# A change to a kernel

A Trainium2 kernel in Tile for eight cores. Each change is traced through the code before it is run; then its result is given, and at the end why.

## The inputs

From the reference program:

~~~python
kernel_name = 'mk_conv_preact_d1_conv_nchw128_15c5c1'
_drawn_inputs = setup_float32
def setup_float32(seed: int = 0):
    np.random.seed(seed)
    _w = jnp.asarray
    def _rec_inputs():
        import jax
        import jax.numpy as jnp
        _gk = jax.random.key(0)
        x = -9.26e-05 + 0.9999 * jax.random.normal(jax.random.fold_in(_gk, 1), (128, 128, 48, 48), jnp.float32)
        return x
    x = _rec_inputs()
    def _L0_conv_setup():
        import jax, jax.numpy as jnp
        import numpy as np
        B, H, W = (128, 48, 48)
        CEN_IN, CEN_OUT, DIR_IN, DIR_OUT, CEN_K, DIR_K = (32, 32, 24, 24, 3, 5)
        C_IN = CEN_IN + 4 * DIR_IN
        def _dwconv(x, k):
            C = x.shape[1]
            return jax.lax.conv_general_dilated(x, k[:, None], window_strides=(1, 1), padding='SAME', dimension_numbers=('NCHW', 'OIHW', 'NCHW'), feature_group_count=C)
        key = jax.random.key(0)
        ks = jax.random.split(key, 8)
        s = 0.1
        return {'x': jax.random.normal(ks[0], (B, C_IN, H, W), dtype=jnp.float32), 'cen_tensor': jax.random.normal(ks[1], (CEN_IN, CEN_K, CEN_K), dtype=jnp.float32) * s, 'dir_tensor': jax.random.normal(ks[2], (DIR_IN, DIR_K), dtype=jnp.float32) * s, 'cen2cen': jax.random.normal(ks[3], (CEN_OUT, CEN_IN), dtype=jnp.float32) * s, 'par2cen': jax.random.normal(ks[4], (CEN_OUT, DIR_IN), dtype=jnp.float32) * s, 'dia2cen': jax.random.normal(ks[5], (CEN_OUT, DIR_IN), dtype=jnp.float32) * s, 'cen2dir': jax.random.normal(ks[6], (DIR_OUT, CEN_IN), dtype=jnp.float32) * s, 'dir2dir': jax.random.normal(ks[7], (DIR_OUT, DIR_IN), dtype=jnp.float32) * s}
    _L0_conv_all = _L0_conv_setup()
    _L0_conv_in = {k: v for k, v in _L0_conv_all.items() if k in ('cen_tensor', 'dir_tensor', 'cen2cen', 'par2cen', 'dia2cen', 'cen2dir', 'dir2dir', )}
    del _L0_conv_all
    return {
        "x": x,
        "L0_conv_cen_tensor": _L0_conv_in["cen_tensor"],
        "L0_conv_dir_tensor": _L0_conv_in["dir_tensor"],
        "L0_conv_cen2cen": _L0_conv_in["cen2cen"],
        "L0_conv_par2cen": _L0_conv_in["par2cen"],
        "L0_conv_dia2cen": _L0_conv_in["dia2cen"],
        "L0_conv_cen2dir": _L0_conv_in["cen2dir"],
        "L0_conv_dir2dir": _L0_conv_in["dir2dir"],
    }
def setup_float32(seed=0):
    import zlib
    import numpy as np
    out = dict(_drawn_inputs(seed))
    spreads = {}
    factors = {}
    for name, (base, spread) in spreads.items():
        noise = np.random.default_rng([zlib.crc32(name.encode()), seed]).standard_normal(out[name].shape)
        drawn = base * np.exp(spread * noise) if base else spread * noise
        out[name] = jnp.asarray(drawn.astype(out[name].dtype))
    for name, factor in factors.items():
        out[name] = (out[name] * factor).astype(out[name].dtype)
    return out
def setup_inputs():
    return {k: jnp.asarray(v).astype(jnp.bfloat16) for k, v in setup_float32(0).items()}
~~~

## The kernel

This version passes the check below.

~~~python
import numpy as np
from concourse import mybir
import concourse.bass as bass
from concourse.expressions import smin, smax
from concourse.libnrt import PhysicalAddress, logical_to_physical_core_id, get_dma_mask_from_physical
bf = mybir.dt.bfloat16
f32 = mybir.dt.float32
ET = mybir.EngineType
AF = mybir.ActivationFunctionType
OP = mybir.AluOpType
HW = 2304
NSLOT = 21
OWN = 4
NBUF = 4
def input_shard_spec():
    return {}
def taps():
    c = [(dy, dx) for dy in (-1, 0, 1) for dx in (-1, 0, 1)]
    c.sort(key=lambda t: t != (0, 0))
    lst = [(0, (t[0] + 1) * 3 + t[1] + 1, t[0], t[1]) for t in c]
    dirs = {2: lambda k: (0, k - 2), 3: lambda k: (k - 2, 0), 4: lambda k: (k - 2, k - 2), 1: lambda k: (k - 2, 2 - k)}
    for seg in (2, 3, 4, 1):
        for k in (0, 1, 3, 4, 2):
            lst.append((seg, k) + dirs[seg](k))
    return lst
TAPS = taps()
NT = len(TAPS)
PER = 2 * NT
SEG_C0 = (0, 96, 32, 56, 80)
def slot_first(s):
    return 1 if s == 0 else 9 + 7 * (s - 1) if s < OWN else 30 + 6 * (s - OWN) - 1
def skipped(s):
    return 8 if s == 0 or s == NSLOT - 1 else 4 + s % 4
def image_of(s, pid):
    if s == NSLOT - 1:
        return {1: 0, 2: 126, 3: 127}[pid]
    return slot_first(s) + pid - (1 if pid > skipped(s) else 0)
def entries(s):
    return [c for c in range(1, 8) if not (c == skipped(s) or (s == NSLOT - 1 and c > 3))]
def local(ch):
    return ch if ch < 32 else ch - 96 if ch >= 104 else (ch - 32) % 24
def seg_of(ch):
    return 0 if ch < 32 else (2, 3, 4, 1)[(ch - 32) // 24]
def kernel(tc, ins, outs):
    nc = tc.nc
    x = ins["x"]
    out = outs[0]
    ov = out.rearrange("b c h w -> b c (h w)")
    W = {k.replace("L0_conv_", ""): v for k, v in ins.items()}
    pid = nc.sync.partition_id()
    e = np.zeros((32, 8, 128), np.float32)
    for k in range(32):
        e[k, 0, k] = 1
    for j in range(4):
        for k in range(24):
            e[k, 1, 32 + 24 * j + k] = 1
            e[k, 2 + j, 32 + 24 * j + k] = 1
    for q in range(4):
        for k in range(32):
            e[k, 6, 32 * q + k] = 1
            if k < 24:
                e[k, 7, 32 * q + 8 + k] = 1
    consts = nc.inline_tensor(e.astype(mybir.dt.np(bf)))
    fc = np.zeros((128, 128 + 10 + 5), np.float32)
    for ch in range(128):
        for m in range(128):
            if local(ch) // 4 == (m % 32) // 4:
                fc[ch, m] = 0.25
        fc[ch, 128 + 2 * seg_of(ch): 130 + 2 * seg_of(ch)] = 1.0
    for p in range(128):
        l = p % 32
        for s in range(5):
            pad = (s == 1 and l < 8) or (s >= 2 and l >= 24)
            fc[p, 138 + s] = 1.0 if pad else 1e-5
    fcd = nc.inline_tensor(fc)
    with tc.sbuf_pool(name="one", bufs=1) as one, tc.sbuf_pool(name="op", bufs=5) as opool, \
            tc.sbuf_pool(name="sm", bufs=3) as sm, tc.sbuf_pool(name="rv", bufs=3) as rvp, \
            tc.psum_pool(name="cv", bufs=7) as cvp, tc.psum_pool(name="sp", bufs=1) as spp:
        cst = one.tile([32, 8, 128], bf, name="cst")
        fct = one.tile([128, 143], f32, name="fct")
        z = one.tile([32, 7, 4, 32], bf, name="z")
        zt = one.tile([32, 14], bf, name="zt")
        tapv = one.tile([128, 19], f32, name="tapv")
        at = [one.tile([128, 128], bf, name=f"at{s}") for s in range(5)]
        wt = [one.tile([128, 128], bf, name=f"wt{t}") for t in range(NT)]
        raws = [one.tile([128, 5, 16, 48], bf, name=f"raw{k}") for k in range(NBUF)]
        ress = [one.tile([128, HW], bf, name=f"res{k}") for k in range(NBUF)]
        dummy = one.tile([128, 1], f32, name="dummy")
        def image_ap(i):
            if i == NSLOT - 1:
                idx = smin(smax(126 * pid - 126, 0), 127)
            else:
                sk = skipped(i)
                idx = pid + slot_first(i)
                if sk < 8:
                    idx = idx - smin(smax(pid - sk, 0), 1)
            return x[bass.ds(idx, 1)]
        def load(i):
            raw, res = raws[i % NBUF], ress[i % NBUF]
            b = image_ap(i)
            cond = None if i < OWN else (pid > 0)
            if i == 0:
                for h in range(2):
                    src = bass.AP(b.tensor, b.offset + 1152 * h, [[HW, 128], [1, 1152]])
                    nc.sync.dma_start(out=res[:, 1152 * h:1152 * h + 1152], in_=src)
            else:
                nc.sync.dma_start(out=res[:], in_=b.rearrange("b c h w -> (b c) (h w)"), cond=cond)
            if i < NSLOT - 1:
                for s in (0, 2, 3, 4, 1):
                    src = bass.AP(b.tensor, b.offset + (SEG_C0[s] * HW - 96), [[576, 4], [HW, 32], [1, 768]])
                    dst = raw[:, s].rearrange("p a b -> p (a b)")
                    nc.sync.dma_start(out=dst, in_=src, cond=cond)
                return
            for s0, ns, c0, cs in ((0, 2, 0, 96), (2, 3, 32, 24)):
                for q in range(4):
                    r0, r1 = max(12 * q - 2, 0), min(12 * q + 14, 48)
                    l0 = r0 - (12 * q - 2)
                    n = (r1 - r0) * 48
                    src = bass.AP(b.tensor, b.offset + (c0 * HW + r0 * 48), [[HW, 32], [cs * HW, ns], [1, n]])
                    dst = raw[32 * q:32 * q + 32, s0:s0 + ns, l0:l0 + r1 - r0, :].rearrange("p s a b -> p s (a b)")
                    nc.sync.dma_start(out=dst, in_=src, cond=cond)
        bns = {}
        def bn(i, k):
            if k == 0:
                bns[i] = sm.tile([128, 6, 6], f32, name="bn")
            nc.vector.bn_stats(out=bns[i][:, k], in_=ress[i % NBUF][:, 384 * k:384 * k + 384])
        def aggr(i):
            mv = sm.tile([128, 2], f32, name="mv")
            st = sm.tile([128, 5, 2], f32, name="st")
            nc.vector.bn_aggr(out=mv[:], in_=bns.pop(i)[:].rearrange("p a b -> p (a b)"))
            nc.vector.scalar_tensor_tensor(out=mv[:, 1:2], in0=mv[:, 0:1], scalar=mv[:, 0:1], in1=mv[:, 1:2], op0=OP.mult, op1=OP.add)
            nc.vector.tensor_tensor(out=st[:], in0=fct[:, 128:138].rearrange("p (a b) -> p a b", b=2),
                                    in1=mv[:].unsqueeze(1).broadcast_to([128, 5, 2]), op=OP.mult)
            return st
        def stats_mm(st):
            sp = spp.tile([128, 5, 2], f32, name="sp")
            nc.tensor.matmul(sp[:].rearrange("p a b -> p (a b)"), fct[:, 0:128], st[:].rearrange("p a b -> p (a b)"), start=True, stop=True)
            return sp
        def post1(sp):
            m2 = sm.tile([128, 5], f32, name="m2")
            sd = sm.tile([128, 5], f32, name="sd")
            mean = sm.tile([128, 5], f32, name="mean")
            nc.vector.tensor_copy(out=mean[:], in_=sp[:, :, 0])
            nc.vector.scalar_tensor_tensor(out=m2[:], in0=mean[:], scalar=-1.0, in1=mean[:], op0=OP.mult, op1=OP.mult)
            nc.vector.tensor_tensor(out=m2[:], in0=sp[:, :, 1], in1=m2[:], op=OP.add)
            nc.vector.scalar_tensor_tensor(out=m2[:], in0=m2[:], scalar=0.0, in1=fct[:, 138:143], op0=OP.max, op1=OP.add)
            nc.scalar.sqrt(out=sd[:], in_=m2[:])
            return mean, sd
        def post2(i, mean, sd, order):
            raw = raws[i % NBUF]
            rs = sm.tile([128, 5], f32, name="rs")
            nbias = sm.tile([128, 5], f32, name="nbias")
            nc.vector.reciprocal(out=rs[:], in_=sd[:])
            nc.vector.scalar_tensor_tensor(out=nbias[:], in0=mean[:], scalar=-1.0, in1=rs[:], op0=OP.mult, op1=OP.mult)
            for s, eng in order:
                v = raw[:, s].rearrange("p a b -> p (a b)")
                if eng == "v":
                    nc.vector.tensor_scalar(out=v, in0=v, scalar1=rs[:, s:s + 1], scalar2=nbias[:, s:s + 1], op0=OP.mult, op1=OP.add)
                else:
                    nc.scalar.activation(out=v, in_=v, func=AF.Identity, scale=rs[:, s:s + 1], bias=nbias[:, s:s + 1])
        def setup_dma():
            nc.vector.memset(z[:], 0.0)
            nc.vector.memset(zt[:], 0.0)
            nc.vector.memset(dummy[:], 1.0)
            nc.gpsimd.dma_start(out=cst[:], in_=consts[:])
            nc.gpsimd.dma_start(out=fct[:], in_=fcd[:])
            nc.scalar.dma_start(out=zt[:, 0:9], in_=W["cen_tensor"].rearrange("c a b -> c (a b)"))
            nc.scalar.dma_start(out=zt[0:24, 9:14], in_=W["dir_tensor"][:])
            for k, nm in enumerate(("cen2cen", "cen2dir", "par2cen", "dir2dir", "dia2cen")):
                o, n = W[nm].shape
                wb = W[nm][:]
                nc.scalar.dma_start(out=z[0:o, k, :, 0:n], in_=bass.AP(wb.tensor, wb.offset, [[n, o], [0, 4], [1, n]]))
            nc.gpsimd.tensor_copy(out=z[:, 5, :, 8:32], in_=z[:, 3, :, 0:24])
            nc.gpsimd.tensor_copy(out=z[:, 6, :, 8:32], in_=z[:, 4, :, 0:24])
            nc.scalar.sqrt(out=dummy[:], in_=dummy[:])
        def setup_w1():
            rep = lambda m: z[:, m].rearrange("p a b -> p (a b)")
            tp = spp.tile([128, 19], f32, name="sp")
            nc.tensor.matmul(tp[:, 0:14], cst[:, 6], zt[:], start=True, stop=True)
            nc.tensor.matmul(tp[:, 14:19], cst[:, 7], zt[:, 9:14], start=True, stop=True)
            nc.scalar.copy(out=tapv[:], in_=tp[:])
            comp = {0: ((0, 0), (1, 1)), 2: ((2, 0), (3, 2)), 3: ((2, 0), (3, 3)), 4: ((4, 0), (3, 4)), 1: ((6, 0), (5, 5))}
            for s in (0, 2, 3, 4, 1):
                ps = cvp.tile([128, 512], f32, name="cv")
                for n, (m, ei) in enumerate(comp[s]):
                    nc.tensor.matmul(ps[:, 0:128], rep(m), cst[:, ei], start=(n == 0), stop=(n == 1))
                nc.scalar.copy(out=at[s][:], in_=ps[:, 0:128])
        def tap_weights(eng, ts):
            for t in ts:
                s, k, dy, dx = TAPS[t]
                col = k if s == 0 else (14 + k if s == 1 else 9 + k)
                sc = tapv[:, col:col + 1]
                if eng == "a":
                    nc.scalar.activation(out=wt[t][:], in_=at[s][:], func=AF.Copy, scale=sc)
                else:
                    e = nc.vector if eng == "v" else nc.gpsimd
                    e.tensor_scalar(out=wt[t][:], in0=at[s][:], scalar1=sc, scalar2=None, op0=OP.mult)
        ps_of, o_of = {}, {}
        def step(q, g):
            i, r = divmod(g, PER)
            ch, t = divmod(r, NT)
            raw, res = raws[i % NBUF], ress[i % NBUF]
            if t == 0:
                ps_of[q] = cvp.tile([128, 512], f32, name="cv")
            ps = ps_of[q]
            s, k, dy, dx = TAPS[t]
            ra, rb = 12 * q + 6 * ch, 12 * q + 6 * ch + 6
            a = max(ra, -dy, 0) - ra
            b = min(rb, 48 - dy) - ra
            ca, cb = max(0, -dx), min(48, 48 - dx)
            pv = ps[:, 0:288].rearrange("p (a b) -> p a b", b=48)[:, a:b, ca:cb]
            l = 6 * ch + 2
            rv = raw[32 * q:32 * q + 32, s, l + a + dy:l + b + dy, ca + dx:cb + dx]
            nc.tensor.matmul(pv, wt[t][32 * q:32 * q + 32, :], rv, start=(t == 0), stop=(t == NT - 1))
            if t == NT - 1:
                sl = slice(ra * 48, rb * 48)
                if i == 0:
                    if (i, ch) not in o_of:
                        o_of[(i, ch)] = opool.tile([128, 4, 288], bf, name=f"oh{ch}", bufs=1)
                    ot = o_of[(i, ch)][:, q]
                else:
                    if i not in o_of:
                        o_of[i] = opool.tile([128, HW], bf, name="o")
                    ot = o_of[i][:, sl]
                nc.vector.tensor_tensor(out=ot, in0=ps[:, 0:288], in1=res[:, sl], op=OP.add)
        nround = [0]
        def issue_round(s, half=None):
            ents = entries(s)
            recv = rvp.tile([128, 6, HW], bf, name="recv")
            rflat = recv[:].rearrange("p a b -> p (a b)")
            wid = HW if half is None else HW // 2
            slot = lambda j, n=1: rflat[:, j * wid:(j + n) * wid]
            if half is not None:
                groups = [[1], [2, 3], [4, 5], [6, 7]]
            else:
                groups = [[c for c in ents if c < 4], [c for c in ents if c >= 4]]
            groups = [g for g in groups if g]
            par = nround[0] % 2
            nround[0] += 1
            with tc.collective(replica_groups=[list(range(8))], shared_outs=[recv[:]], sems=len(groups), stream=f"s{par}",
                               alternate_barrier_sems=True) as cc:
                for arm in tc.SwitchCoreId([ET.Pool, ET.SP], n=128):
                    r = arm.logical % 8
                    tgt = arm.logical - r
                    if r == 0:
                        if half is not None:
                            oh = ov[image_of(s, 0)].rearrange("c (q k n) -> c k q n", q=4, k=2)[:, half]
                            for q in range(4):
                                nc.sync.dma_start(out=oh[:, q], in_=o_of[(0, half)][:, q])
                        elif s < OWN:
                            nc.sync.dma_start(out=ov[image_of(s, 0)], in_=o_of[s][:])
                        cc.wait_entry_barrier(synchronizes=[])
                        for gi, g in enumerate(groups):
                            j0, n = ents.index(g[0]), len(g)
                            cc.wait_inc(cc.sems[gi], sum(16 if c < 4 else 8 for c in g), acquire=[slot(j0, n)])
                            imgs = [image_of(s, c) for c in g]
                            if half is not None:
                                for k in range(n):
                                    dst = ov[imgs[k]].rearrange("c (q k n) -> c k q n", q=4, k=2)[:, half]
                                    nc.sync.dma_start(out=dst, in_=slot(j0 + k).rearrange("p (q n) -> p q n", q=4))
                            elif imgs == list(range(imgs[0], imgs[0] + n)):
                                nc.sync.dma_start(out=ov[imgs[0]:imgs[0] + n].rearrange("b c f -> c b f"),
                                                  in_=slot(j0, n).rearrange("p (b f) -> p b f", b=n))
                            else:
                                for k in range(n):
                                    nc.sync.dma_start(out=ov[imgs[k]], in_=slot(j0 + k))
                    elif r in ents:
                        d = logical_to_physical_core_id(tgt, 0)
                        pa = PhysicalAddress.from_phys(d, 0)
                        m = get_dma_mask_from_physical(arm.pa.phys, d)
                        gi = [k for k, g in enumerate(groups) if r in g][0]
                        src = o_of[s][:] if half is None else o_of[(0, half)][:].rearrange("p a b -> p (a b)")
                        cc.remote_dma(slot(ents.index(r)), src, remote_sem=cc.sems[gi], pid=pa.pnc,
                                      routing_id=arm.pa.rid, dma_engine_mask=m)
                    else:
                        cc.wait_entry_barrier(synchronizes=[])
        STEADY = ((0, "v"), (2, "a"), (3, "a"), (4, "a"), (1, "a"))
        FIRST = ((0, "v"), (2, "a"), (3, "v"), (4, "a"), (1, "v"))
        N = NSLOT
        with tc.manual_schedule(engines={ET.PE, ET.DVE, ET.Activation}):
            load(0)
            setup_dma()
            load(1)
            load(2)
            setup_w1()
            for k in range(6):
                bn(0, k)
            st0 = aggr(0)
            tap_weights("a", range(12))
            tap_weights("p", range(20, NT))
            tap_weights("v", range(12, 16))
            m0, s0 = post1(stats_mm(st0))
            post2(0, m0, s0, FIRST)
            tap_weights("v", range(16, 20))
            for k in range(6):
                bn(1, k)
            st = aggr(1)
            for t in range(PER * N + 21):
                i, r = divmod(t, PER)
                if i < N:
                    if r == 22 and i + 3 < N:
                        load(i + 3)
                    if r in (29, 36, 43, 50, 51, 57) and i + 2 < N:
                        bn(i + 2, (29, 36, 43, 50, 51, 57).index(r))
                    if i + 1 < N:
                        if r == 7 and i > 0:
                            st = aggr(i + 1)
                        if r == (14 if i else 26):
                            ms = post1(stats_mm(st))
                        if r == (21 if i else 31):
                            post2(i + 1, *ms, STEADY if i else FIRST)
                for q in range(4):
                    g = t - 7 * q
                    if 0 <= g < PER * N:
                        step(q, g)
                if t == 49:
                    issue_round(0, 0)
                if r == 21 and i >= 1:
                    issue_round(i - 1, 1 if i == 1 else None)
            issue_round(N - 1)
~~~

## The check

Each version is built for the chip and then run in the instruction-level simulator with its race detector on. The run must end, and the outputs must be finite and agree with the reference within bounds. A version can fail by a data race, a semaphore race, a deadlock, NaN or inf, wrong values, a read of memory that it has not written, or a refusal by the build. The simulator fills memory that was never written with NaN and refuses most reads of bytes that still belong to an earlier tile. Tile gives a tile its slot at its first write; tiles of one tag take their slots in the order in which the code first writes them, while other ready work may be reordered; a deadlock over slots is found when the kernel is built.

## Change 1, to the kernel above

~~~diff
--- before.py
+++ after.py
@@ -10,8 +10,18 @@
 OP = mybir.AluOpType
 HW = 2304
 NSLOT = 21
-OWN = 4
+OWN = 3
 NBUF = 4
+STAG = 3
+EXCL = {0: ()}
+for _s in range(1, 20):
+    EXCL[_s] = (1,) if _s % 4 == 0 else (4 + (_s - _s // 4) % 4,)
+EXCL[20] = (5, 6, 7)
+ACTIVE = [[c for c in range(8) if c not in EXCL[s] and (c > 0 or s < OWN)] for s in range(NSLOT)]
+FIRST_IMG = [1]
+for _s in range(NSLOT - 2):
+    FIRST_IMG.append(FIRST_IMG[-1] + len(ACTIVE[_s]))
+assert FIRST_IMG[-1] + len(ACTIVE[NSLOT - 2]) == 125 and len(ACTIVE[NSLOT - 1]) == 4
 def input_shard_spec():
     return {}
 def taps():
@@ -27,16 +37,12 @@
 NT = len(TAPS)
 PER = 2 * NT
 SEG_C0 = (0, 96, 32, 56, 80)
-def slot_first(s):
-    return 1 if s == 0 else 9 + 7 * (s - 1) if s < OWN else 30 + 6 * (s - OWN) - 1
-def skipped(s):
-    return 8 if s == 0 or s == NSLOT - 1 else 4 + s % 4
-def image_of(s, pid):
+def image_of(s, core):
     if s == NSLOT - 1:
-        return {1: 0, 2: 126, 3: 127}[pid]
-    return slot_first(s) + pid - (1 if pid > skipped(s) else 0)
+        return {1: 0, 2: 125, 3: 126, 4: 127}[core]
+    return FIRST_IMG[s] + ACTIVE[s].index(core)
 def entries(s):
-    return [c for c in range(1, 8) if not (c == skipped(s) or (s == NSLOT - 1 and c > 3))]
+    return [c for c in ACTIVE[s] if c > 0]
 def local(ch):
     return ch if ch < 32 else ch - 96 if ch >= 104 else (ch - 32) % 24
 def seg_of(ch):
@@ -88,11 +94,10 @@
         dummy = one.tile([128, 1], f32, name="dummy")
         def image_ap(i):
             if i == NSLOT - 1:
-                idx = smin(smax(126 * pid - 126, 0), 127)
+                idx = smin(smin(smax(1000 * pid - 1000, 0), pid + 123), 127)
             else:
-                sk = skipped(i)
-                idx = pid + slot_first(i)
-                if sk < 8:
+                idx = pid + (FIRST_IMG[i] - (0 if i < OWN else 1))
+                for sk in EXCL[i]:
                     idx = idx - smin(smax(pid - sk, 0), 1)
             return x[bass.ds(idx, 1)]
         def load(i):
@@ -162,17 +167,17 @@
             nc.vector.memset(z[:], 0.0)
             nc.vector.memset(zt[:], 0.0)
             nc.vector.memset(dummy[:], 1.0)
-            nc.gpsimd.dma_start(out=cst[:], in_=consts[:])
-            nc.gpsimd.dma_start(out=fct[:], in_=fcd[:])
             nc.scalar.dma_start(out=zt[:, 0:9], in_=W["cen_tensor"].rearrange("c a b -> c (a b)"))
             nc.scalar.dma_start(out=zt[0:24, 9:14], in_=W["dir_tensor"][:])
+            nc.gpsimd.dma_start(out=cst[:], in_=consts[:])
             for k, nm in enumerate(("cen2cen", "cen2dir", "par2cen", "dir2dir", "dia2cen")):
                 o, n = W[nm].shape
                 wb = W[nm][:]
-                nc.scalar.dma_start(out=z[0:o, k, :, 0:n], in_=bass.AP(wb.tensor, wb.offset, [[n, o], [0, 4], [1, n]]))
+                nc.gpsimd.dma_start(out=z[0:o, k, :, 0:n], in_=bass.AP(wb.tensor, wb.offset, [[n, o], [0, 4], [1, n]]))
+            nc.gpsimd.dma_start(out=fct[:], in_=fcd[:])
+            nc.scalar.sqrt(out=dummy[:], in_=dummy[:])
             nc.gpsimd.tensor_copy(out=z[:, 5, :, 8:32], in_=z[:, 3, :, 0:24])
             nc.gpsimd.tensor_copy(out=z[:, 6, :, 8:32], in_=z[:, 4, :, 0:24])
-            nc.scalar.sqrt(out=dummy[:], in_=dummy[:])
         def setup_w1():
             rep = lambda m: z[:, m].rearrange("p a b -> p (a b)")
             tp = spp.tile([128, 19], f32, name="sp")
@@ -232,6 +237,8 @@
             slot = lambda j, n=1: rflat[:, j * wid:(j + n) * wid]
             if half is not None:
                 groups = [[1], [2, 3], [4, 5], [6, 7]]
+            elif s < OWN:
+                groups = [[1], [2, 3], [c for c in ents if c >= 4]]
             else:
                 groups = [[c for c in ents if c < 4], [c for c in ents if c >= 4]]
             groups = [g for g in groups if g]
@@ -288,33 +295,35 @@
             st0 = aggr(0)
             tap_weights("a", range(12))
             tap_weights("p", range(20, NT))
-            tap_weights("v", range(12, 16))
+            nc.gpsimd.memset(ress[3][:], 0.0)
+            nc.gpsimd.memset(raws[3][:], 0.0)
+            tap_weights("v", range(12, 15))
             m0, s0 = post1(stats_mm(st0))
             post2(0, m0, s0, FIRST)
-            tap_weights("v", range(16, 20))
+            tap_weights("v", range(15, 20))
             for k in range(6):
                 bn(1, k)
-            st = aggr(1)
-            for t in range(PER * N + 21):
+            BN_AT = (38, 41, 44, 47, 50, 53)
+            for t in range(PER * N + 3 * STAG):
                 i, r = divmod(t, PER)
                 if i < N:
-                    if r == 22 and i + 3 < N:
+                    if r == 12 and i + 3 < N:
                         load(i + 3)
-                    if r in (29, 36, 43, 50, 51, 57) and i + 2 < N:
-                        bn(i + 2, (29, 36, 43, 50, 51, 57).index(r))
+                    if r in BN_AT and i + 2 < N:
+                        bn(i + 2, BN_AT.index(r))
                     if i + 1 < N:
-                        if r == 7 and i > 0:
+                        if r == (9 if i else 17):
                             st = aggr(i + 1)
-                        if r == (14 if i else 26):
+                        if r == (17 if i else 24):
                             ms = post1(stats_mm(st))
-                        if r == (21 if i else 31):
+                        if r == (25 if i else 27):
                             post2(i + 1, *ms, STEADY if i else FIRST)
                 for q in range(4):
-                    g = t - 7 * q
+                    g = t - STAG * q
                     if 0 <= g < PER * N:
                         step(q, g)
-                if t == 49:
+                if t == NT + 3 * STAG:
                     issue_round(0, 0)
-                if r == 21 and i >= 1:
+                if r == 10 and i >= 1:
                     issue_round(i - 1, 1 if i == 1 else None)
             issue_round(N - 1)
~~~

### Trace

1. Hunks in order.
- OWN 4→3. STAG, EXCL, ACTIVE and FIRST_IMG replace `slot_first`/`skipped`; `image_of` and `entries` follow them.
- `image_ap`: index expressions into `x`.
- `setup_dma`: five `z` loads move from `nc.scalar` to `nc.gpsimd`; `cst`, `fct` and the dummy sqrt move.
- `issue_round`: three groups for full rounds with s<3.
- Prologue: gpsimd memsets of `ress[3]`, `raws[3]`; DVE taps split at 15; `aggr(1)` moves into the loop.
- Loop: stagger 7→3; new trip numbers for load, bn, aggr, post1, post2 and rounds.

2. Image tables. EXCL[1]=(5,), [2]=(6,), [3]=(7,), [4]=(1,), [5]=(4,), and so on to [19]=(7,). Slot 0 has 8 active cores, slots 1 and 2 have 7 each, slots 3 to 19 have 6 each. FIRST_IMG[19] = 1+8+14+96 = 119, and 119+6 = 125. Slot 20 has [1,2,3,4] with images 0, 125, 126, 127. Both asserts hold and 128 images are covered once.

3. Does `image_ap` agree with `image_of`? Slot 0: pid+1 in both. Slot 1, core 6: 6+9-1 = 14, and ACTIVE index 5 gives 9+5 = 14. Slot 4 (core 1 excluded, FIRST_IMG 29): core 2 reads 2+28-1 = 29, index 0 gives 29. Slot 19, core 6: 6+118 = 124, index 5 gives 124. Slot 20: pid 1 gives min(0,124)=0; pid 2 gives min(1000,125)=125; pid 3 126; pid 4 127; pids 5 to 7 clamp to 127. They agree.

4. Bounds of the reads. Only slots below 20 start 96 elements before a channel; the smallest image there is 1, at slot 0, pid 0. The largest is slot 19, pid 7: 125, whose overrun of 96 elements stays inside `x`. Slot 20, which holds images 0 and 127, uses the exact row ranges. No access leaves the tensor.

5. With OWN=3, core 0 skips load(3), so who writes buffer 3 on core 0? Slots 0, 1, 2 fill buffers 0 to 2; buffer 3 would be unwritten when bn(3) reads `ress[3]` at t=58+38. The lines `nc.gpsimd.memset(ress[3][:], 0.0)` and `nc.gpsimd.memset(raws[3][:], 0.0)` cover both full tiles, come before load(3) at t=12, and the DMA on other cores is ordered after them by Tile's write tracking. SBUF is legal for GpSimd.

6. Can core 0's idle slots reach inf? Buffer 3: the statistics are zero, the variance becomes 1e-5 or 1.0, rs is at most about 316, and raw stays 0·rs+0. Buffers 0 to 2 keep images and are normalised again with rs near 1. The values stay finite, and no round sends them: ents never contains 0 and `elif s < OWN` keeps core 0's own store to slots 0 to 2.

7. `setup_dma`. The inputs are bf16 and `z` is bf16, so the move makes no cast. `z` is memset on DVE before the loads; `z[:, 5]` and `z[:, 6]` are copied after loads 3 and 4 in code order, and Tile derives those waits. The source repeats through step 0 and the destination names each element once. `fct` arrives last but its reader `aggr(0)` is later in code and waits on it. `dummy` is memset before the sqrt. Closed.

8. Taps: "a" writes 0 to 11, "p" 20 to 28, "v" 12 to 14 then 15 to 19. All 29 `wt` tiles are written before the loop.

9. Buffer reuse. NT=29, PER=58. Quadrant 3 of image i-1 finishes at g=58i-1, t=58i+8. load(i+3) targets buffer (i-1)%4 at r=12, after r=8. Image 0: load(3) goes to the fresh buffer at t=12. At i=17, load(20) goes to buffer 0, whose image 16 ended at r=8. Every former reader is written before the load, so Tile orders them.

10. Statistics order. i=0: aggr(1) at t=17 from bn(1) in the prologue, post1 at 24, post2 at 27; image 1 is first read at t=58. i=1: aggr(2) at r=9, with its six bn calls at t=38, 41, 44, 47, 50, 53 of i=0; post1 at 17, post2 at 25. `st` is set before t=24 in trip 0. i=19: aggr(20) uses bn from i=18; no bn follows as i+2=21. At most two `bn` tiles live in 3 slots.

11. Could the fixed PE/DVE/ACT orders form a cycle? DVE st, PE `sp`, DVE mean and m2, ACT sqrt, DVE reciprocal, then ACT and DVE scaling: every wait points to an earlier instruction in code order. `sp` has one slot; tp is read by the ACT copy before the first `sp` is needed. No forward wait appears.

12. PSUM. Seven `cv` banks plus one `sp` are 8. Quadrant q opens a tile at 29k+3q and closes at 29k+28+3q. The allocation seven back from q0 of round k is q1 of round k-2, closed at 29(k-1)+2, well before 29k. Different row tiles always write different `cv` tiles, as the Trainium skill's PSUM page requires: row tiles may not use one bank at once. The centre tap with start covers all 288 columns.

13. Are outputs complete when rounds are issued? Half 0: quadrant 3's add is at t=28+9=37; the round is at t=38. Half 1: add at 57+9=66; round at t=68. Full image i-1: add at r=8, round at r=10. The last image is issued after a loop of 58·21+9 trips, whose last trip holds its add. No KeyError on `o_of`. `o` has 5 slots: image 6's first write at t=376 follows round 1, issued at t=126.

14. Semaphores and slots. Slot 1: ents [1,2,3,4,6,7], groups [1],[2,3],[4,6,7], waits 16, 32, 24. Slot 4: ents 2 to 7, groups [2,3],[4..7], waits 32 and 32. Slot 20: [1,2,3] and [4], waits 48 and 8. The amount per sender keeps the rule of 16 below core 4 and 8 from it on; each member uses the same group's sem by `r in g`. Six full slots fit `recv`; seven halves take 8064 of 13824 elements. The printed lines do not show how sems of a stream are recycled; three lies between the counts 2 and 4 already used.

15. Stores. Slot 1 group [4,6,7]: images 13, 14, 15, contiguous, and `slot(3, 3)` matches ents order. Slot 20: [0,125,126] takes the per-image branch; [127] takes the single one. Core 1, excluded in slot 4, falls to the `else` arm with the entry barrier.

16. Does a core's SP order now block? Round i-1 at r=10 precedes load(i+3) at r=12, with senders needing only images already loaded; core 0's waits need sends of image i-1, not its later loads. No cycle follows.

17. Weighing: the riskiest new access is core 0's read of buffer 3 without a load, closed by the two gpsimd memsets. Indices, waits and buffer lifetimes all close; the remaining doubt is the unseen recycling of collective sems. The forecast is a pass.

Verdict before the run: it passes the check (chance of passing: 88 in 100).

### Result

The version passed the check.

## Why change 1 passed

A near version read memory that it had not written, or went out of bounds:

~~~text
concourse.bass_interp.WorkerFailure: Worker process crashed during simulation: 1 (exit code 1)
Worker 1 raised RuntimeError: Attempt to read data for sbuf tensor res3_162 (id: 52) accessed memory that's uninitialized
~~~

From that version to this one:

~~~diff
--- before.py
+++ after.py
@@ -296,4 +296,6 @@
             tap_weights("a", range(12))
             tap_weights("p", range(20, NT))
+            nc.gpsimd.memset(ress[3][:], 0.0)
+            nc.gpsimd.memset(raws[3][:], 0.0)
             tap_weights("v", range(12, 15))
             m0, s0 = post1(stats_mm(st0))
~~~

The place most likely to break was buffer 3 on core 0. `OWN` falls to 3 while `NBUF` stays 4, so `cond = None if i < OWN else (pid > 0)` now masks `load(3)` where pid is 0. Slots 0 to 2 fill only buffers 0 to 2, and every later load of that buffer is masked on core 0 too. `bn` and `post2` carry no condition and still run there.

The kernel is kept right by `nc.gpsimd.memset(ress[3][:], 0.0)` and `nc.gpsimd.memset(raws[3][:], 0.0)`, which cover both tiles before `load(3)` in code order.

The near version differs by exactly these two lines and stopped on `res3_162`, "memory that's uninitialized". The reader is likely `bn(3)`, first issued at t = 58+38 = 96. The message names neither the instruction nor how worker 1 maps to a core. It does not test the `raws[3]` memset, whose first core 0 reader is `post2(3)`, issued later, at t = 116+25 = 141. That line without its partner was not run.

In the kernel before the change `OWN = 4` made `load(3)` unconditional. The deciding rule, that unwritten memory may as a rule not be read, comes from the check and the message; the missing writer comes from the code.

On a chip. No chip run of this version is shown, and a pass in the simulator leaves that open.

The trace in hindsight. The forecast was right. Step 5 decided it: it found the unwritten buffer 3 on core 0, named `bn(3)` at t=58+38, and closed it with the two memsets, which is what the near run confirms for `ress[3]`. Recounted and standing: 119+6 = 125, the first image after slot 19, the 29(k-1)+2 closing trip, the half-round trips 38 and 68, and the waits 16, 32, 24. Step 14 left open how the sems of a stream are recycled, since those lines are not printed; the pass settles that for the simulator only.

To carry over. When a constant that bounds unconditional loads drops below the number of rotating buffers, check for each core that every buffer is written before its first unconditional read.
